# A change to a kernel

A Trainium2 kernel in Tile. Each change is traced through the code before it is run; then its result is given, and at the end why.

## The inputs

From the reference program:

~~~python
kernel_name = 'mk_gnn_ffn_d2_gnn_r16_4c6610'
~~~

The reference program's inputs, by name, type and shape:

~~~text
x: float32 [3125, 256]
src: int32 [103125]
dst: int32 [103125]
L0_gnn_W1: float32 [256, 256]
L0_gnn_al1: float32 [256]
L0_gnn_ar1: float32 [256]
L0_gnn_b1: float32 [256]
L0_gnn_W2: float32 [256, 256]
L0_gnn_al2: float32 [256]
L0_gnn_ar2: float32 [256]
L0_gnn_b2: float32 [256]
L0_gnn_W3: float32 [256, 256]
L0_gnn_al3: float32 [256]
L0_gnn_ar3: float32 [256]
L0_gnn_b3: float32 [256]
L0_ffn_gate_w: float32 [256, 16]
L0_ffn_gate_b: float32 [16]
L0_ffn_w1: float32 [16, 256, 512]
L0_ffn_w2: float32 [16, 256, 512]
L0_ffn_w3: float32 [16, 512, 256]
L1_gnn_W: float32 [256, 256]
L1_gnn_M: float32 [256, 256]
L1_ffn_W1: float32 [256, 1024]
L1_ffn_b1: float32 [1024]
L1_ffn_Wg: float32 [1024, 8]
L1_ffn_bg: float32 [8]
L1_ffn_Wd: float32 [8, 1024, 256]
L1_ffn_bd: float32 [8, 256]
~~~

## The kernel

This version passes the check below. Parts that the changes do not touch are left out, as marked.

~~~python
# ... lines 1 to 4 stand in the diff
from concourse.bass import ds
from concourse.masks import make_identity
from concourse._compat import with_exitstack
F32 = mybir.dt.float32
F16 = mybir.dt.float16
BF16 = mybir.dt.bfloat16
I32 = mybir.dt.int32
U8 = mybir.dt.uint8
F32R = mybir.dt.float32r
AF = mybir.ActivationFunctionType
OP = mybir.AluOpType
AX = mybir.AxisListType
PSUM = bass.MemoryType.PSUM
DRAM = bass.MemoryType.DRAM
P = 128
N = 3125
NT = 25
LAST = N - (NT - 1) * P
NP = NT * P
D = 256
KD = D // P
E = 103125
EP = 125
ET = E // EP
# ... lines 29 to 31 left out
NW = -(-N // W)
# ... lines 33 to 36 left out
CHUNK = 512
# ... lines 38 to 40 left out
    return bass.AP(tensor=ap.tensor, offset=ap.offset, ap=[[0, P], [1, n]])
def build_adjacency(tc, src, dst, ident, ct, neg):
    nc = tc.nc
    with tc.tile_pool(name="edges", bufs=1) as ep, \
         tc.tile_pool(name="erow", bufs=2) as rp:
# ... lines 46 to 49 left out
        key = ep.tile([EP, ET], F32, name="key")
# ... lines 51 to 116 left out
        with tc.tile_pool(name="oh", bufs=2) as op_, \
             tc.tile_pool(name="ctb", bufs=2) as cp, \
             tc.tile_pool(name="acc", bufs=1, space=PSUM) as ap_, \
             tc.tile_pool(name="adjps", bufs=2, space=PSUM) as tp:
# ... lines 121 to 128 left out
                    acc = ap_.tile([P, 4, 512], F32, name="acc")
# ... lines 130 to 193 left out
    ps = pp.tile([P, D], F32, name="ps_m")
# ... lines 195 to 202 left out
def first_max(nc, wp, p, n, e, iota):
    m = wp.tile([P, n], F32, name="fm_m")
    nc.vector.tensor_reduce(m, p, AX.X, OP.max)
    at = wp.tile([P, n, e], F32, name="fm_at")
    nc.vector.tensor_tensor(at, p, m[:, :, None].to_broadcast([P, n, e]), op=OP.is_equal)
    places = iota[:, None, :].to_broadcast([P, n, e])
    nc.vector.tensor_tensor(at, at, places, op=OP.mult)
    i = wp.tile([P, n], F32, name="fm_i")
    nc.vector.tensor_reduce(i, at, AX.X, OP.min)
    hot = wp.tile([P, n, e], F32, name="fm_hot")
# ... lines 213 to 223 left out
def attention_layers(tc, x, ident, eps, ct, neg, src, dst, layers):
    nc = tc.nc
    with tc.tile_pool(name="gw", bufs=1) as cp, tc.tile_pool(name="gh", bufs=2) as hp:
# ... lines 227 to 236 left out
        def fresh():
            h = hp.tile([P, NT, D + 1], F32, name="h")
            nc.gpsimd.memset(h[:, :, D:], 1.0)
            return h, hp.tile([P, NT], F32, name="el"), hp.tile([P, NT], F32, name="er")
# ... lines 241 to 249 left out
        with tc.tile_pool(name="gr", bufs=1) as rp, tc.tile_pool(name="gb", bufs=2) as bp, \
             tc.tile_pool(name="gs", bufs=3) as wp, \
             tc.tile_pool(name="gpt", bufs=3, space=PSUM) as tp, \
# ... lines 253 to 255 left out
            for i in range(3):
# ... lines 257 to 264 left out
                for b in range(NT):
# ... lines 266 to 279 left out
                    acc = op_.tile([P, D + 1], F32, name="acc")
# ... lines 281 to 303 left out
                    yT = wp.tile([P, KD, P], F32, name="yT")
# ... lines 305 to 309 left out
def expert_layer(tc, x, xnT, iota, gate_w, gate_b, w1, w2, w3):
    nc = tc.nc
    with tc.tile_pool(name="e1", bufs=1) as cp, tc.tile_pool(name="ew", bufs=2) as ep, \
# ... lines 313 to 337 left out
        with tc.tile_pool(name="ep1", bufs=3, space=PSUM) as pp, \
             tc.tile_pool(name="ep2", bufs=2, space=PSUM) as po:
# ... lines 340 to 403 left out
    row = cp.tile([nh, P], F32, name="t_b1r")
# ... lines 405 to 407 left out
        ps = pp.tile([P, nh], F32, name="ps_b1")
# ... lines 409 to 465 left out
    before = cp.tile([P, P], BF16, name="before")
    nc.gpsimd.memset(before, 1.0)
    nc.gpsimd.affine_select(before, before, pattern=[[1, P]], compare_op=OP.is_gt, fill=0.0, base=0,
                            channel_multiplier=-1)
# ... lines 470 to 476 left out
    for _ in range(times):
        nc.tensor.matmul(ps, held, rows, start=True, stop=True)
def independent(tc, group, made):
    tc.declare_no_dep(made.ins, group=group, reason="rows of different tokens")
# ... lines 481 to 485 left out
        self.tc, self.ident, self.eps, self.iota, self.rows, self.sums = tc, ident, eps, iota, rows, sums
        self.before, self.every = count
# ... lines 488 to 495 left out
        self.real = cp.tile([P, NT], F32, name="real")
        nc.gpsimd.memset(self.real, 1.0)
        nc.gpsimd.affine_select(self.real, self.real, pattern=[[-P, NT]], compare_op=OP.is_gt, fill=0.0, base=N,
                                channel_multiplier=-1)
# ... lines 500 to 503 left out
        self.first = cp.tile([P, NX0], F32, name="first0")
        nc.gpsimd.iota(self.first, pattern=[[NP, NX0]], base=0, channel_multiplier=0,
                       allow_small_or_imprecise_dtypes=True)
# ... lines 507 to 511 left out
        tiles = range(t0, t0 + n)
# ... lines 513 to 528 left out
                row = rp.tile([P, ROW0], F32, name="row")
# ... lines 530 to 596 left out
        slot = cp.tile([1, SUBS], F32, name="more_slot")
        nc.gpsimd.iota(slot, pattern=[[1, SUBS]], base=0, channel_multiplier=0, allow_small_or_imprecise_dtypes=True)
        last = cp.tile([1, SUBS], F32, name="more_last")
        nc.gpsimd.iota(last, pattern=[[0, SUBS // 2], [SHARE, 2]], base=NX0 * NP, channel_multiplier=0,
                       allow_small_or_imprecise_dtypes=True)
# ... lines 602 to 610 left out
        nc.vector.tensor_tensor(slot, slot, skip, op=OP.subtract)
        nc.vector.tensor_scalar(slot, slot, float(SHARE), float(EACH * P), op0=OP.mult, op1=OP.add)
        nc.vector.scalar_tensor_tensor(slot, expert, float(NP), slot, op0=OP.mult, op1=OP.add)
        nc.vector.tensor_tensor(table[:, 1], slot, last, op=OP.min)
def routed_experts(tc, x, room, ident, rows, sums, places, w1, w2, w3, load):
# ... lines 616 to 618 left out
    with tc.tile_pool(name="rw", bufs=3) as ep, tc.tile_pool(name="rx", bufs=2) as xp, \
         tc.tile_pool(name="rs", bufs=2) as sp, tc.tile_pool(name="ry", bufs=3) as yp, \
         tc.tile_pool(name="rm", bufs=1) as mp, tc.tile_pool(name="rw3", bufs=2) as op_, \
         tc.tile_pool(name="rpt", bufs=2, space=PSUM) as tp, \
         tc.tile_pool(name="rp1", bufs=2, space=PSUM) as pp, \
         tc.tile_pool(name="rp2", bufs=2, space=PSUM) as po:
        def turn(e):
            xs = xp.tile([P, nq, ROW0], F32, name="xs")
            for q, n in ((0, nq),) if e else ((0, 1), (1, 1), (2, nq - 2)):
                at = e * NP + q * P
                nc.sync.dma_start(xs[:, q:q + n], rows[at:at + n * P].rearrange("(q p) f -> p q f", p=P))
            xsT = xp.tile([P, KD, EACH * P], F32, name="xsT")
            for k in range(KD):
                ps = tp.tile([P, EACH * P], F32, name="ps_x")
                for q in range(nq):
                    nc.tensor.transpose(ps[:, q * P:(q + 1) * P], xs[:, q, k * P:(k + 1) * P], ident)
                nc.scalar.copy(xsT[:, k], ps)
            return xs, xsT
        def fetch(e, behind):
            a = ep.tile([P, KD, HID0], F32, name="w1")
            b = ep.tile([P, KD, HID0], F32, name="w2")
            o = op_.tile([P, nh, D], F32, name="w3")
            if 0 < e < 3:
                for to in (a, b, o):
                    nc.gpsimd.tensor_copy(to[:, 0, 0:1], behind)
            dma = (nc.sync if 0 < e < 3 else nc.scalar).dma_start
            dma(a, w1[e].rearrange("(k p) h -> p k h", p=P))
            dma(b, w2[e].rearrange("(k p) h -> p k h", p=P))
            dma(o, w3[e].rearrange("(k p) f -> p k f", p=P))
            return a, b, o
        def first(xsT, a, b):
# ... lines 650 to 661 left out
        def second(e, xs, hid, o, between=None):
            who = xp.tile([P, nq], I32, name="who")
# ... lines 664 to 717 left out
        def second_more(slot, xs, hid, own):
# ... lines 719 to 722 left out
            for half, *_ in own:
                y = yp.tile([P, D], F32, name="y")
                nc.vector.tensor_scalar(y[:SHARE], ps[half], xs[half, D + 1:D + 2], None, op0=OP.mult)
                who = yp.tile([P, 1], I32, name="who1")
                nc.gpsimd.tensor_copy(who[:SHARE], xs[half, D:D + 1])
                nc.gpsimd.indirect_dma_start(
                    out=sums[:, :], out_offset=bass.IndirectOffsetOnAxis(ap=who[:SHARE], axis=0), in_=y[:SHARE],
                    in_offset=None, bounds_check=NP + CAP0 - 1, oob_is_err=True, compute_op=OP.add)
# ... lines 731 to 756 left out
def routed_top1(tc, x, xnT, ident, iota, count, weights, rows, out, over):
    nc = tc.nc
    before, every = count
    (a, b1, (g, fold), gb), (d, bd) = weights
    nh = HID1 // P
    with tc.tile_pool(name="u1", bufs=1) as cp:
        first = cp.tile([P, NX1], F32, name="first")
        nc.gpsimd.iota(first, pattern=[[NP, NX1]], base=0, channel_multiplier=0,
                       allow_small_or_imprecise_dtypes=True)
# ... lines 766 to 768 left out
        real = cp.tile([P, NT], F32, name="real")
        nc.gpsimd.memset(real, 1.0)
        nc.gpsimd.affine_select(real, real, pattern=[[-P, NT]], compare_op=OP.is_gt, fill=0.0, base=N,
                                channel_multiplier=-1)
# ... lines 773 to 779 left out
        rest = cp.tile([1, 1], I32, name="rest")
        end = cp.tile([1, 4, 2 * NX1], F32, name="end")
        nc.vector.memset(end, 0.0)
        with tc.tile_pool(name="uh", bufs=2) as hp, tc.tile_pool(name="uw", bufs=2) as wp, \
             tc.tile_pool(name="ur", bufs=6) as rp, \
# ... lines 785 to 787 left out
             tc.tile_pool(name="upt", bufs=2, space=PSUM) as tp:
            for c in range(0, NP, CHUNK):
# ... lines 790 to 810 left out
                top, hot = first_max(nc, wp, z, nt, NX1, iota)
# ... lines 812 to 831 left out
                for i, (q, t) in enumerate(tiles):
                    row = rp.tile([P, ROW1], F32, name="row")
# ... lines 834 to 858 left out
            slot = cp.tile([1, SLOTS], F32, name="slot")
# ... lines 860 to 874 left out
        def slots(which, pools):
            xp, sp, tp, po = pools
            def multiply(hs, hsT, bias, e):
                ps = po.tile([P, D], F32, name="ps_y")
                for j in range(nh):
                    nc.tensor.matmul(ps, hsT[:, j], d[:, ds(e, 1), j, :].rearrange("p o f -> p (o f)"),
                                     start=(j == 0), stop=(j == nh - 1))
                y = sp.tile([P, D], F32, name="y")
                nc.vector.tensor_tensor(bias, ps, bias, op=OP.add)
                nc.vector.scalar_tensor_tensor(y, bias, hs[:, HID1 + D + 1:], hs[:, HID1:HID1 + D], op0=OP.mult,
                                               op1=OP.add)
                who = sp.tile([P, 1], I32, name="who")
                nc.vector.tensor_copy(who, hs[:, HID1 + D:HID1 + D + 1])
                independent(tc, "out", nc.gpsimd.indirect_dma_start(
                    out=out, out_offset=bass.IndirectOffsetOnAxis(ap=who, axis=0), in_=y, in_offset=None,
                    bounds_check=N - 1, oob_is_err=False))
            ready = None
            for s in which:
                e = nc.values_load(table[0:1, 0, s:s + 1], engines=(mybir.EngineType.PE, mybir.EngineType.SP), min_val=0,
                                   max_val=NX1 - 1, skip_runtime_bounds_check_because="min with the last expert")
# ... lines 895 to 902 left out
                for h in range(0, nh, 4):
# ... lines 904 to 906 left out
                    nc.scalar.copy(hsT[:, h:h + 4], ps)
                if ready:
                    multiply(*ready)
                ready = hs, hsT, bias, e
            multiply(*ready)
        def pools(stack, bufs):
            return [stack.enter_context(tc.tile_pool(name=name, bufs=b, **kw)) for name, b, kw in (
                ("vx", min(4, bufs), {}), ("vs", bufs, {}), ("vpt", min(4, bufs), dict(space=PSUM)),
                ("vpo", min(3, bufs), dict(space=PSUM)))]
        with ExitStack() as stack:
            slots(range(USUAL), pools(stack, 6))
        more = nc.values_load(rest[0:1, 0:1], min_val=0, max_val=1, skip_runtime_bounds_check_because="0 or 1")
        with tc.If(more > 0), ExitStack() as stack:
            slots(range(USUAL, SLOTS), pools(stack, 2))
PAIR = 2 * P
GROUPS = [(c, min(PAIR, N - c)) for c in range(0, N, PAIR)]
LIMIT = 60.0
WARM = 24
# ... lines 925 to 944 stand in the diff
    w, al, ar, b = layers[i]
    we = cp.tile([P, KD, D + 2], F32, name="we")
    at = cp.tile([P, 2, D], F32, name="wa")
    bt = cp.tile([P, D], F32, name="wb")
    if behind is not None:
        for to in (we[:, 0], at[:, 0], at[:, 1], bt):
# ... lines 951 to 964 left out
def counts_of(counts, a):
    n = PAIR if a < len(GROUPS) - 1 else 64
    return counts[:, a * NT * PAIR:a * NT * PAIR + NT * n].rearrange("p (s d) -> p s d", d=n)
def block(big, d=D):
    return big.tile([P, NT * ROW], F32, name="big")[:, :NT * d].rearrange("p (t d) -> p t d", d=d)
class Sources:
    def __init__(self, tc, big, small):
        self.nc = tc.nc
        self.h = block(big, ROW)
        self.rho = self.h[:, :, D + 1]
        self.lr = small.tile([P, 2, NT], F32, name="lr")
# ... lines 976 to 988 stand in the diff
        nc.scalar.activation(self.rho[:r, t:t + n], self.lr[:r, 0, t:t + n], AF.Exp, scale=0.8)
        for i, ps in enumerate(pss):
            nc.scalar.activation(self.h[:r, t + i, :D], ps[:r, :D], AF.Copy, scale=self.h[:r, t + i, D:D + 1])
def dense_attention(tc, dram, counts, x_in, big, ident, eps, layers, src, dst, rows, high, make_router, over, count):
    nc = tc.nc
    with tc.tile_pool(name="dw", bufs=1) as cp, tc.tile_pool(name="dwl", bufs=2) as wl, \
         tc.tile_pool(name="dsm", bufs=2) as small:
        top = cp.tile([P, 4], F32, name="top")
        x = block(big)
        with tc.tile_pool(name="dp", bufs=6) as pmp, tc.tile_pool(name="ds", bufs=2) as sp, \
             tc.tile_pool(name="dpa", bufs=2, space=PSUM) as ap_, \
             tc.tile_pool(name="dpm", bufs=2, space=PSUM) as pp:
            first = ExitStack()
            lp = first.enter_context(tc.tile_pool(name="dl", bufs=1))
# ... lines 1003 to 1006 left out
            now = Sources(tc, big, small)
            ohp = first.enter_context(tc.tile_pool(name="doh", bufs=2))
            kp = first.enter_context(tc.tile_pool(name="dpc", bufs=2, space=PSUM))
            counter = Counter(tc, lp, ohp, locator, counts)
            apart = Apart(tc, cp, dram, locator, *count, ident, top)
            steps = apart.rank(pp, counter.iota_s)
            prepare = {(2, 20): apart.bounds}
            prepare.update({at: lambda: next(steps, None) for at in RANK})
            pairs = [range(-(-c // (BATCH * WIN)), -(-(c + n) // (BATCH * WIN))) for c, n in GROUPS]
# ... lines 1016 to 1018 left out
            def statistics(t0, n):
                for t in range(t0, t0 + n):
                    st = sp.tile([P, 6], F32, name="st")
# ... lines 1022 to 1029 left out
            turned = ap_.tile([P, 2, CHUNK], F32, name="acc")
            made = ap_.tile([P, 2, CHUNK], F32, name="acc")
# ... lines 1032 to 1034 left out
            def turn(a):
                c, n = GROUPS[a]
                xTs = []
                for j, q in enumerate(range(0, n, P)):
                    t, r = (c + q) // P, min(P, n - q)
                    xn = sp.tile([P, D], F32, name=f"y{j}")
                    (nc.gpsimd if j else nc.vector).tensor_scalar(xn, x[:, t], mv[:, t, 0:1], rstd[:, 0, t:t + 1],
                                                                  op0=OP.subtract, op1=OP.mult)
                    to = turned[:, a % 2, j * D:(j + 1) * D]
                    for k in range(KD):
                        nc.tensor.transpose(to[:, k * P:(k + 1) * P], xn[:, k * P:(k + 1) * P], ident)
                    xT = sp.tile([P, KD, P], F32, name=f"yT{j}")
                    nc.scalar.copy(xT, to.rearrange("p (k r) -> p k r", k=KD))
                    xTs.append(xT[:, :, :r])
                return xTs
            statistics(0, EARLY)
            spreads(0, EARLY)
            xTs = turn(0)
# ... lines 1053 to 1055 left out
            for a, (c, n) in enumerate(GROUPS):
                pairs_now = [ahead.pop(0) for _ in range(min(1, len(ahead)) if 2 * a >= EARLY else 0)]
                for pair in pairs_now:
                    counter.make(pair, 0)
                while stats and len(stats) > (NT - EARLY) * (EARLY // 2 - a - 2) // (EARLY // 2 - 1):
                    statistics(stats.pop(0), 1)
# ... lines 1062 to 1064 left out
                later = turn(a + 1) if a + 1 < len(GROUPS) else None
                now.put(pp, c // P, min(P, n), xTs, we, [made[:, a % 2, :D + 2]])
                xTs = later
                for pair in pairs_now:
                    counter.add(kp, pair)
            def terms(now, a):
                c, n = GROUPS[a]
                ps = pp.tile([P, PAIR], F32, name="ps_m")
                for q in range(0, n, P):
                    nc.tensor.transpose(ps[:, q:q + P], now.lr[:, 1, (c + q) // P:(c + q) // P + 1].to_broadcast([P, P]),
                                        ident)
# ... lines 1076 to 1083 stand in the diff
                bt_i = bt
                if last:
                    wp = third.enter_context(tc.tile_pool(name="ro", bufs=2))
                    rp = third.enter_context(tc.tile_pool(name="ror", bufs=4))
                    zp = third.enter_context(tc.tile_pool(name="rop", bufs=1, space=PSUM))
                    router = make_router(third.enter_context(tc.tile_pool(name="roc", bufs=1)))
                    y_out = block(big)
                    nc.gpsimd.memset(y_out[:, NT - 1], 0.0)
                    nxt, we_n = None, None
                else:
                    nxt = Sources(tc, big, small)
                    we_n, bt, products = attention_weights(tc, wl, cp, layers, i + 1, now.rho[:, NT - 1:])
                    products()
                apart_now, now_apart = i == 1, []
                if apart_now:
                    hold = ExitStack()
                    hp = hold.enter_context(tc.tile_pool(name="hp", bufs=1))
                    hq = hold.enter_context(tc.tile_pool(name="hq", bufs=1, space=PSUM))
                    def finished(t, acc, b=bt_i, nxt=nxt, w=we_n):
                        col = hp.tile([P, 1], F32, name="apart_col", bufs=2)
# ... lines 1104 to 1119 stand in the diff
                    tiles = [(q, (c + q) // P, min(P, n - q)) for q in range(0, n, P)]
# ... lines 1121 to 1127 stand in the diff
                        for q, t, r in tiles:
                            xi = sp.tile([P, D], F32, name=f"y{q // P}")
                            nc.sync.dma_start(xi[:r], x_in[t * P:t * P + r])
# ... lines 1131 to 1143 stand in the diff
                                m = min(SOME, NT - s)
                                few = sp.tile([P, SOME, n], F32, name="few")
                                nc.vector.tensor_tensor(few[:, :m], tau[:, None, :n].to_broadcast([P, m, n]),
                                                        now.rho[:, s:s + m, None].to_broadcast([P, m, n]), op=OP.max)
                                nc.vector.tensor_tensor(few[:, :m], few[:, :m], edges[:, s:s + m, :n], op=OP.mult)
                            at = s % 2 * (P // 2)
# ... lines 1150 to 1160 stand in the diff
                        if i == 0 and (a, s) in prepare:
                            prepare[a, s]()
                        if apart_now and (a, s) == (APART, BEGIN):
                            apart.begin(hp, hq, pp, now.lr)
                        if apart_now and (a, s) == (APART, FETCH):
                            for b in range(RING):
                                apart.fetch(b)
                        while now_apart and now_apart[0][0] <= (a - APART) * NT + s:
                            now_apart.pop(0)[1]()
                        if s == 2 and fills:
                            for e in empties:
                                nc.gpsimd.tensor_scalar(e, tau[:, 0:1], 0.0, None, op0=OP.mult)
                        if s % 8 == 2 and fills:
                            fills.pop(0)()
                        if ahead and s % 3 == 0:
                            counter.make(ahead[0], ACT_OH, tau[:, 0:1] if a == 0 and s < 6 else None)
                            ready.append((s + 2, ahead.pop(0)))
                    def divide(tiles=tiles, acc=acc, rest=rest, b=bt_i, last=last):
                        col = sp.tile([P, 2], F32, name="col")
                        nt, r0 = len(tiles), tiles[0][2]
                        weight = acc[:r0, :nt, D]
                        if r0 <= P // 2:
                            both = sp.tile([P, D], F32, name="y1")
                            nc.scalar.copy(both[:r0], acc[P // 2:P // 2 + r0, 0, :D])
                            nc.scalar.copy(col[:r0, 1:], acc[P // 2:P // 2 + r0, 0, D:D + 1])
# ... lines 1186 to 1189 left out
                        nc.vector.reciprocal(col[:r0, :nt], col[:r0, :nt])
                        for j, (q, t, r) in enumerate(tiles):
                            if last:
                                to, add = y_out[:r, t], rest[j][:r]
                            else:
                                y = sp.tile([P, D], F32, name=f"y{j}")
                                rest.append(y)
# ... lines 1197 to 1203 stand in the diff
                        later += [(9 - sooner, norm), (11 - sooner, gate), (14 - sooner, send)]
                    for j, (q, t, r) in enumerate(tiles if not last else []):
                        def onward(j=j, t=t, r=r, rest=rest, nxt=nxt, w=we_n, save=(i == 0)):
                            ps = pp.tile([P, KD, P], F32, name="ps_m")
                            for k in range(KD):
                                nc.tensor.transpose(ps[:, k, :r], rest[j][:r, k * P:(k + 1) * P], ident[:r, :r])
                            yT = sp.tile([P, KD, P], F32, name=f"yT{j}")
                            nc.scalar.activation(yT[:, :, :r], ps[:, :, :r], AF.Relu)
# ... lines 1212 to 1224 stand in the diff
            for _, what in later:
                what()
            router.finish(wp, zp, over)
            ps = pp.tile([4, P], F32, name="ps_m")
            nc.tensor.transpose(ps, top, ident)
            most = cp.tile([4, 1], F32, name="most")
            nc.vector.tensor_reduce(most, ps, AX.X, OP.max)
            ps = pp.tile([1, 4], F32, name="ps_m")
            nc.tensor.transpose(ps, most, ident[:4, :4])
            nc.vector.tensor_reduce(high, ps, AX.X, OP.max)
            third.close()
    return y_out
def normalised(nc, wp, pp, x, t0, n, xnT, ident, eps):
# ... lines 1238 to 1245 left out
    for i in range(n):
        xn = wp.tile([P, D], F32, name="n_xn")
        nc.vector.tensor_scalar(xn, x[:, t0 + i], mv[:, i, 0:1], rstd[:, i:i + 1], op0=OP.subtract, op1=OP.mult)
        ps = pp.tile([P, KD, P], F32, name="ps_n")
        for k in range(KD):
            nc.tensor.transpose(ps[:, k], xn[:, k * P:(k + 1) * P], ident)
        nc.scalar.copy(xnT[:, :, (t0 + i) * P:(t0 + i + 1) * P], ps)
def dense_sum(tc, x, xnT, counts, ws, wm, ident, eps, total):
    nc = tc.nc
    with tc.tile_pool(name="s1", bufs=1) as cp, tc.tile_pool(name="sb", bufs=4) as bp, \
         tc.tile_pool(name="sy", bufs=2) as yp, \
         tc.tile_pool(name="spm", bufs=2, space=PSUM) as mp, tc.tile_pool(name="spo", bufs=2, space=PSUM) as po, \
         tc.tile_pool(name="spt", bufs=2, space=PSUM) as tp:
# ... lines 1259 to 1263 left out
                ps = mp.tile([P, D], F32, name="ps_m")
# ... lines 1265 to 1268 left out
        later = []
        for a, (c, n) in enumerate(GROUPS):
            edges = counts_of(counts, a)
            tiles = [(q, (c + q) // P, min(P, n - q)) for q in range(0, n, P)]
            n += n % 2
            acc = po.tile([P, 2, 2, D], F32, name="acc")
# ... lines 1275 to 1295 left out
        row = cp.tile([P, 1], F32, name="seen_row")
# ... lines 1297 to 1299 left out
        ps = mp.tile([1, 1], F32, name="ps_m")
        nc.tensor.matmul(ps, row, ones, start=True, stop=True)
# ... lines 1302 to 1331 left out
WIN = 5
BATCH = 8
HALF = BATCH // 2
TW = 2
# ... lines 1336 to 1338 left out
ER = 25
NR = E // ER
RE = 11 * ER
NHEAD = 33
PARTS = 5
ROUND = 12582912.0
PW = N // WIN // PARTS
PP = PW + PW % 2
BATCHES = -(-N // (BATCH * WIN))
class Locator:
    def __init__(self, tc, cp, dram, src, dst, ident, room):
        nc = self.nc = tc.nc
        self.ident = ident
        self.room, self.used = room, 7 * NT * PAIR
        self.low = cp.tile([P, BATCHES, BATCH * TW, 2], F16, name="low")
        self.key = cp.tile([P, BATCHES, BATCH * TW, 2], F16, name="key")
# ... lines 1355 to 1358 left out
        whole = self.take(NHEAD * ER, I32)
# ... lines 1360 to 1377 left out
        self.edges = [self.take(2 * RE, I32).rearrange("p (u e) -> p u e", u=2) for _ in range(PARTS)]
        self.work = [self.take(P * TW, F32) for _ in range(3)]
        self.whole = [self.take(P * TW, I32) for _ in range(2)]
        self.less, self.rows = less, rows
        def find(j, pp, behind=None):
# ... lines 1383 to 1398 left out
            for u, (of, name) in enumerate(self.lists):
                if j == PARTS - 1:
# ... lines 1401 to 1406 left out
                    of = self.padded = to
                of = of.rearrange("(t e) -> t e", e=ER)
                nc.gpsimd.indirect_dma_start(
                    out=self.edges[j][:PW, u], out_offset=None, in_=of,
                    in_offset=bass.IndirectOffsetOnAxis(ap=at[:PW], axis=0), bounds_check=NR - 1, oob_is_err=False)
# ... lines 1412 to 1414 left out
        at = self.used
        self.used += -(-size // 4) * 4
        return self.room[:, at:at + size].bitcast(dtype)
    def finish(self, j, pp, behind=None):
        nc, n = self.nc, P * TW
        rel, held, low = (w[:PW] for w in self.work)
# ... lines 1421 to 1430 left out
        nc.vector.tensor_tensor(held, held, rel, op=OP.is_equal)
        nc.vector.scalar_tensor_tensor(rel, high, float(WIN), rel, op0=OP.mult, op1=OP.add)
        nc.vector.scalar_tensor_tensor(rel, rel, 1.0, held, op0=OP.add, op1=OP.mult)
        w0 = j * PW
        for of, to in ((low, self.low), (rel, self.key)):
            ps = pp.tile([P, TW, P], F32, name="ps_m")
# ... lines 1437 to 1444 left out
class Counter:
    def __init__(self, tc, cp, op, at, counts):
        nc = self.nc = tc.nc
        self.low, self.low32, self.key, self.op, self.counts = at.low, at.low32, at.key, op, counts
# ... lines 1449 to 1454 left out
        self.made = {}
        end = GROUPS[-1][1]
        nc.gpsimd.memset(counts_of(counts, len(GROUPS) - 1)[:, :, end:end + end % 2], 0.0)
    def make(self, batch, act, behind=None):
        nc, op = self.nc, self.op
        tiles = TW * min(BATCH, N // WIN - batch * BATCH)
# ... lines 1461 to 1470 left out
        for to, iota, of, i in ((ohk, self.iota_k, self.key, 0), (ohs, self.iota_s, self.low, act)):
# ... lines 1472 to 1477 left out
        self.made[batch] = ohs, ohk
# ... lines 1479 to 1490 left out
    def keep(self, acc, d0, m):
        nc, end = self.nc, d0 + m * WIN
        cut = min(end, (d0 // PAIR + 1) * PAIR)
        whole, part = divmod(cut - d0, WIN)
        to = counts_of(self.counts, d0 // PAIR)
        if whole:
            nc.scalar.copy(to[:, :, d0 % PAIR:d0 % PAIR + whole * WIN].rearrange("p s (u d) -> p u s d", u=whole),
                           acc[:, :whole])
        if part:
            nc.scalar.copy(to[:, :, PAIR - part:PAIR], acc[:, whole, :, :part])
        if cut < end:
            over = counts_of(self.counts, d0 // PAIR + 1)
            rest = (WIN - part) % WIN
            if rest:
                nc.scalar.copy(over[:, :, :rest], acc[:, whole, :, part:])
            after = m - whole - (1 if rest else 0)
            if after:
                nc.scalar.copy(over[:, :, rest:rest + after * WIN].rearrange("p s (u d) -> p u s d", u=after),
                               acc[:, m - after:m])
class Apart:
    def __init__(self, tc, cp, dram, locator, before, every, ident, top):
        nc = self.nc = tc.nc
        self.cp, self.dram, self.locator, self.ident, self.top = cp, dram, locator, ident, top
        self.before, self.every = before, every
        self.ends = cp.tile([P, FEW + 1, 2], F32, name="ends")
        self.key = cp.tile([P, FEW], F32, name="heavy_key")
        self.width = sum(n for _, n in SLOTS_OF)
        self.who = cp.tile([P, self.width], I32, name="apart_who")
        self.table = dram.tile([N, ROW], F32, name="apart_rows")
    def save(self, sources, t, r):
        self.nc.sync.dma_start(self.table[t * P:t * P + r], sources.h[:r, t])
    def bounds(self):
        nc, at, w = self.nc, self.locator, slice(0, PW)
        rel, junk = (at.take(RE, F32) for _ in range(2))
        self.hot = at.take(FEW * P, F32).rearrange("p (t j) -> p t j", j=P)
# ... lines 1526 to 1539 left out
    def rank(self, pp, numbers):
        nc, small = self.nc, self.small
        heavy, upto = (small[:, 18 + j * FEW // 2:18 + (j + 1) * FEW // 2].bitcast(BF16) for j in range(2))
# ... lines 1543 to 1547 left out
        ps = pp.tile([P, FEW], F32, name="ps_m")
        nc.tensor.matmul(ps, self.before, heavy, start=True, stop=False)
        nc.tensor.matmul(ps, self.every, upto, start=False, stop=True)
# ... lines 1551 to 1553 left out
        nc.vector.tensor_tensor(self.key, ps, far, op=OP.add)
# ... lines 1555 to 1562 left out
    def hots(self, to):
        for t in range(FEW):
            self.nc.vector.tensor_scalar(to[:, t], self.numbers, self.key[:, t:t + 1], None, op0=OP.is_equal)
    def collect(self, pp, numbers):
        nc, small = self.nc, self.small
        self.numbers = numbers
        self.hots(self.hot)
        rest = small[:, :2 * FEW].rearrange("p (t u) -> p t u", u=2)
        nc.vector.tensor_scalar(rest[:, :, 0], self.ends[:, :FEW, 0], float(OWN), None, op0=OP.add)
        nc.vector.tensor_scalar(rest[:, :, 1], self.ends[:, :FEW, 1], -float(OWN), None, op0=OP.add)
        yield
        ps = pp.tile([P, 2], F32, name="ps_m")
        for t in range(FEW):
            nc.tensor.matmul(ps, self.hot[:, t], rest[:, t], start=(t == 0), stop=(t == FEW - 1))
        yield
        nc.vector.tensor_copy(self.ends[:, FEW], ps)
        at = small[:, 8:8 + FEW + 1].bitcast(I32)
        nc.vector.tensor_copy(at, self.ends[:, :, 0])
        c = 0
        for t, n in SLOTS_OF:
            nc.gpsimd.indirect_dma_start(
                out=self.who[:, c:c + n], out_offset=None, in_=self.locator.padded.rearrange("(e o) -> e o", o=1),
                in_offset=bass.IndirectOffsetOnAxis(ap=at[:, t:t + 1], axis=0), bounds_check=E, oob_is_err=False)
            c += n
        yield
        nc.vector.tensor_scalar(self.who, self.who, 0, N - 1, op0=OP.max, op1=OP.min)
    def begin(self, hp, hq, pp, lr):
        nc = self.nc
        self.hp, self.hq = hp, hq
        numbers = hp.tile([P, P], F32, name="numbers")
        nc.gpsimd.iota(numbers, pattern=[[1, P]], base=0, channel_multiplier=0, allow_small_or_imprecise_dtypes=True)
        self.numbers = numbers
        hot = hp.tile([P, FEW, P], F32, name="hot")
        self.hots(hot)
        self.back = hp.tile([P, FEW, P], F32, name="hotT")
        ps = pp.tile([P, FEW, P], F32, name="ps_m")
        for t in range(FEW):
            nc.tensor.transpose(ps[:, t], hot[:, t], self.ident)
        nc.scalar.copy(self.back, ps)
        self.tau = hp.tile([P, FEW + 1], F32, name="apart_tau")
        nc.scalar.activation(self.tau[:, :FEW], lr[:, 1, :FEW], AF.Exp, scale=-0.8)
        ps = pp.tile([P, 1], F32, name="ps_m")
        for t in range(FEW):
            nc.tensor.matmul(ps, hot[:, t], self.tau[:, t:t + 1], start=(t == 0), stop=(t == FEW - 1))
        nc.scalar.copy(self.tau[:, FEW:], ps)
        self.real = hp.tile([P, self.width], F32, name="apart_real")
        c = 0
        for t, n in SLOTS_OF:
            nc.vector.tensor_scalar(self.real[:, c:c + n], numbers[:, :n], self.ends[:, t, 1:2], None, op0=OP.is_lt)
            c += n
        self.ring = {}
# ... lines 1614 to 1635 stand in the diff
                state["acc"] = self.hp.tile([P, D + 1], F32, name="apart_acc", bufs=2)
                nc.vector.tensor_scalar(state["acc"], row[:, j, :D + 1], co[:, j:j + 1], None, op0=OP.mult)
            else:
                nc.vector.scalar_tensor_tensor(state["acc"], row[:, j, :D + 1], co[:, j:j + 1], state["acc"],
                                               op0=OP.mult, op1=OP.add)
        def expand(t):
            ps = state["ps"] = self.hq.tile([P, D + 1], F32, name="apart_ps")
            nc.tensor.matmul(ps, self.back[:, t], state["heavy"], start=True, stop=True)
        def gather(t):
# ... lines 1645 to 1665 stand in the diff
    empty0 = cp.tile([P, CAP0 // P, ROW0], F32, name="empty0")
    nc.gpsimd.memset(empty0, 0.0)
    nc.gpsimd.iota(empty0[:, :, D], pattern=[[P, CAP0 // P]], base=SPARE, channel_multiplier=1,
                   allow_small_or_imprecise_dtypes=True)
    empty1 = cp.tile([P, ROW1], F32, name="empty1")
    nc.gpsimd.memset(empty1, 0.0)
    nc.gpsimd.iota(empty1[:, HID1 + D:HID1 + D + 1], pattern=[[0, 1]], base=SPARE, channel_multiplier=1,
                   allow_small_or_imprecise_dtypes=True)
    to = [(rows0[e * NP:e * NP + CAP0].rearrange("(q p) f -> p q f", p=P), empty0) for e in range(NX0)]
    for e in range(NX1):
        for h in (0, CAP1 // 2):
            to.append((rows1[e * NP + h:e * NP + h + CAP1 // 2].rearrange("(q p) f -> p q f", p=P),
                       empty1[:, None, :].to_broadcast([P, CAP1 // 2 // P, ROW1])))
    to.append((rows1[NX1 * NP:], empty1))
    to.append((rows0[NX0 * NP:], empty0[:, 0]))
    return [lambda o=o, i=i: nc.sync.dma_start(o, i) for o, i in to], [empty0[:, 0, 0:1], empty1[:, 0:1]]
@with_exitstack
def routed(ctx: ExitStack, tc: tile.TileContext, i: dict, out: bass.AP, over):
    nc = tc.nc
    const = ctx.enter_context(tc.tile_pool(name="const", bufs=1))
    dram = ctx.enter_context(tc.tile_pool(name="dram", bufs=1, space=DRAM))
    ident, eps, iota = constants(tc, const)
# ... lines 1688 to 1692 left out
    big = ctx.enter_context(tc.tile_pool(name="big", bufs=2))
    early = ctx.enter_context(tc.tile_pool(name="early", bufs=1))
    more = early.tile([1, 3, SUBS], I32, name="more")
    with tc.tile_pool(name="counts", bufs=1) as kp:
        counts = kp.tile([P, NT * ((len(GROUPS) - 1) * PAIR + 64)], U8, name="counts")
# ... lines 1698 to 1700 left out
        with tc.tile_pool(name="s0", bufs=1) as sp:
# ... lines 1702 to 1711 left out
def load_nodes(nc, x, x_in, first=0, end=NT):
# ... lines 1713 to 1719 left out
    ident = const.tile([P, P], F32, name="ident")
# ... lines 1721 to 1731 left out
def general(ctx: ExitStack, tc: tile.TileContext, i: dict, out: bass.AP):
    nc = tc.nc
    const = ctx.enter_context(tc.tile_pool(name="gen", bufs=1))
    dram = ctx.enter_context(tc.tile_pool(name="gend", bufs=1, space=DRAM))
    x, ident, eps, iota = setup(tc, const, i)
# ... lines 1737 to 1783 left out
~~~

## The check

Each version is built for the chip and then run in the instruction-level simulator with its race detector on. The run must end, and the outputs must be finite and agree with the reference within bounds. A version can fail by a data race, a semaphore race, a deadlock, NaN or inf, wrong values, a read of memory that it has not written, or a refusal by the build. The simulator fills memory that was never written with NaN and refuses most reads of bytes that still belong to an earlier tile. Tile gives a tile its slot at its first write; tiles of one tag take their slots in the order in which the code first writes them, while other ready work may be reordered; a deadlock over slots is found when the kernel is built.

## Change 1, to the kernel above

~~~diff
--- before.py
+++ after.py
@@ -1,4 +1,5 @@
 from contextlib import ExitStack
+import math
 import concourse.bass as bass
 import concourse.tile as tile
 from concourse import mybir
@@ -925,20 +926,24 @@
 FIND = [(0, 2), (1, 12), (3, 4), (4, 16)]
 FINISH = [(0, 20), (2, 16), (4, 4), (5, 16)]
 TERMS = 18
+EARLIER = 16
 EARLY = 8
 SOME = 6
 ROW = D + 2
 APART = 2
 FEW = 2 * APART
-OWN = 40
+OWN = 38
 HEAVY = 20
 SLOTS_OF = [(FEW, HEAVY)] + [(t, OWN) for t in range(FEW)]
 BATCH_OF = 4
+BATCHES_OF = [(t, k, min(BATCH_OF, n - k)) for t, n in SLOTS_OF for k in range(0, n, BATCH_OF)]
 RING = 5
-START = 22
-FETCH = 14
-BEGIN = 4
+LANDED = 19.0
+FETCH = 11
+BEGIN = 0
 RANK = [(5, 0), (5, 4), (5, 6), (5, 9), (5, 14), (5, 17), (6, 8)]
+EVERY = 1.31
+STEP, LAST_STEP = 0.976, 0.25
 HELD = 64.0
 def attention_weights(tc, cp, one, layers, i, behind=None):
     nc = tc.nc
@@ -976,13 +981,17 @@
         for to in (self.h[:, NT - 1], self.lr[:, :, NT - 1]):
             self.nc.gpsimd.memset(to, 0.0)
     def put(self, pp, t, r, xTs, w, at=()):
-        nc, n = self.nc, len(xTs)
-        pss = []
+        self.keep(t, r, self.multiply(pp, r, xTs, w, at))
+    def multiply(self, pp, r, xTs, w, at=()):
+        nc, pss = self.nc, []
         for i, xT in enumerate(xTs):
             ps = at[i] if i < len(at) else pp.tile([P, D + 2], F32, name="ps_m")
             for k in range(KD):
                 nc.tensor.matmul(ps[:r], xT[:, k], w[:, k], start=(k == 0), stop=(k == KD - 1))
             pss.append(ps)
+        return pss
+    def keep(self, t, r, pss):
+        nc, n = self.nc, len(pss)
         for i, ps in enumerate(pss):
             nc.vector.tensor_scalar(self.lr[:r, :, t + i], ps[:r, D:], -HELD, HELD, op0=OP.max, op1=OP.min)
         nc.scalar.activation(self.h[:r, t:t + n, D], self.lr[:r, 0, t:t + n], AF.Exp, scale=0.2)
@@ -1076,8 +1085,25 @@
                 tau = sp.tile([P, PAIR], F32, name="tau")
                 nc.scalar.activation(tau[:, :n], ps[:, :n], AF.Exp, scale=-0.8)
                 return tau
+            def onward_steps(at, y, t, r, name, nxt, w, save):
+                held = {}
+                def turn():
+                    ps = pp.tile([P, KD, P], F32, name="ps_m")
+                    for k in range(KD):
+                        nc.tensor.transpose(ps[:, k, :r], y()[:r, k * P:(k + 1) * P], ident[:r, :r])
+                    yT = held["yT"] = sp.tile([P, KD, P], F32, name=name)
+                    nc.scalar.activation(yT[:, :, :r], ps[:, :, :r], AF.Relu)
+                def multiply():
+                    held["ps"] = nxt.multiply(pp, r, [held["yT"][:, :, :r]], w)
+                def keep():
+                    nxt.keep(t, r, held["ps"])
+                    if save:
+                        save.save(nxt, t, r)
+                return [(at, turn), (at + 1, multiply), (at + 4, keep)]
             third = ExitStack()
             later = []
+            tau_next = None
+            now_step = [0]
             fills = []
             for i in range(3):
                 last = i == 2
@@ -1104,16 +1130,12 @@
                         nc.vector.tensor_scalar(col, acc[:, D:], 1e-30, None, op0=OP.max)
                         nc.vector.reciprocal(col, col)
                         nc.vector.scalar_tensor_tensor(acc[:, :D], acc[:, :D], col, b, op0=OP.mult, op1=OP.add)
-                        def on():
-                            ps = pp.tile([P, KD, P], F32, name="ps_m")
-                            for k in range(KD):
-                                nc.tensor.transpose(ps[:, k], acc[:, k * P:(k + 1) * P], ident)
-                            yT = hp.tile([P, KD, P], F32, name="apart_yT")
-                            nc.scalar.activation(yT, ps, AF.Relu)
-                            nxt.put(pp, t, P, [yT], w)
-                        now_apart.insert(0, (now_apart[0][0] + 6 if now_apart else 0, on))
-                        now_apart.sort(key=lambda e: e[0])
+                        later.extend(onward_steps(now_step[0] + 1, lambda: acc, t, P, "yT1", nxt, w, None))
+                        later.sort(key=lambda e: e[0])
                     now_apart += apart.events(finished)
+                order = ExitStack()
+                if apart_now:
+                    order.enter_context(tc.manual_schedule())
                 for a, (c, n) in enumerate(GROUPS):
                     if apart_now and a < APART:
                         continue
@@ -1121,7 +1143,7 @@
                     edges = counts_of(counts, a)
                     ahead = list(pairs[a + 1]) if i == 0 and a + 1 < len(GROUPS) else []
                     ready = []
-                    tau = tau_next if a > (APART if apart_now else 0) else terms(now, a)
+                    tau = tau_next or terms(now, a)
                     acc = ap_.tile([P, 2, CHUNK], F32, name="acc")
                     rest = []
                     if last:
@@ -1131,13 +1153,18 @@
                             nc.gpsimd.tensor_tensor(xi[:r], xi[:r], bt_i[:r], op=OP.add)
                             rest.append(xi)
                     for s in range(NT):
-                        if s == TERMS and a + 1 < len(GROUPS):
-                            tau_next = terms(now, a + 1)
+                        now_step[0] = s
+                        if s == (EARLIER if apart_now else TERMS):
+                            if a + 1 < len(GROUPS):
+                                tau_next = terms(now, a + 1)
+                            else:
+                                tau_next = None if last else terms(nxt, 0 if apart_now else APART)
                         if i == 0 and (a, s) in FINISH:
                             locator.finish(FINISH.index((a, s)) + 1, pp)
                         if i == 0 and (a, s) in FIND:
                             locator.find(FIND.index((a, s)) + 1, kp, tau[:, 0:1])
-                        while later and later[0][0] == s:
+                        later.sort(key=lambda e: e[0])
+                        while later and later[0][0] <= s:
                             later.pop(0)[1]()
                         if n <= P // 2:
                             if s % SOME == 0:
@@ -1150,11 +1177,12 @@
                             nc.tensor.matmul(acc[at:at + n, 0, :D + 1], few[:, s % SOME], now.h[:, s, :D + 1], start=(s < 2),
                                              stop=(s >= NT - 2))
                         else:
+                            of = (s + FEW) % NT if last and a == 0 else s
                             pm = pmp.tile([P, PAIR], F32, name="pm")
-                            nc.vector.scalar_tensor_tensor(pm[:, :n], tau[:, :n], now.rho[:, s:s + 1],
-                                                           edges[:, s, :n], op0=OP.max, op1=OP.mult)
+                            nc.vector.scalar_tensor_tensor(pm[:, :n], tau[:, :n], now.rho[:, of:of + 1],
+                                                           edges[:, of, :n], op0=OP.max, op1=OP.mult)
                             for j, (q, t, r) in enumerate(tiles):
-                                nc.tensor.matmul(acc[:r, j, :D + 1], pm[:, q:q + r], now.h[:, s, :D + 1], start=(s == 0),
+                                nc.tensor.matmul(acc[:r, j, :D + 1], pm[:, q:q + r], now.h[:, of, :D + 1], start=(s == 0),
                                                  stop=(s == NT - 1))
                         while ready and ready[0][0] <= s:
                             counter.add(kp, ready.pop(0)[1])
@@ -1197,7 +1225,8 @@
                                 to, add = y[:r], b[:r]
                             nc.vector.scalar_tensor_tensor(to, acc[:r, j, :D], col[:r, j:j + 1], add, op0=OP.mult,
                                                            op1=OP.add)
-                    sooner = 2 if a == len(GROUPS) - 2 else 0
+                    later = [(at - NT, what) for at, what in later]
+                    sooner = 2 if a == len(GROUPS) - 2 else 5 if i == 0 and a == len(GROUPS) - 1 else 0
                     later.append((8 - sooner, divide))
                     if last:
                         norm, gate, send = router.group(wp, rp, zp, y_out, tiles[0][1], len(tiles))
@@ -1212,13 +1241,21 @@
                             nxt.put(pp, t, r, [yT[:, :, :r]], w)
                             if save:
                                 apart.save(nxt, t, r)
-                        later.append((10 + 3 * j, onward))
+                        if apart_now or sooner == 5:
+                            later += onward_steps(10 + 3 * j - sooner, lambda j=j, rest=rest: rest[j], t, r, f"yT{j}", nxt, we_n,
+                                                  None if apart_now else apart)
+                        else:
+                            later.append((10 + 3 * j, onward))
                     if i == 0 and a == 1:
                         fills, empties = spare_rows(tc, cp, *rows)
                 if i == 0:
                     first.close()
+                for _, what in now_apart:
+                    what()
                 if apart_now:
-                    assert not now_apart
+                    later = [(at - NT, what) for at, what in later]
+                order.close()
+                if apart_now:
                     hold.close()
                 nc.vector.tensor_reduce(top[:, i:i + 1], now.lr, AX.XY, OP.max, apply_absolute_value=True)
                 now = nxt
@@ -1614,22 +1651,24 @@
     def fetch(self, b):
         nc = self.nc
         row = self.hp.tile([P, BATCH_OF, ROW], F32, name="apart_row", bufs=RING)
-        for j in range(BATCH_OF):
-            q = b * BATCH_OF + j
+        q = sum(m for _, _, m in BATCHES_OF[:b])
+        for j in range(BATCHES_OF[b][2]):
             nc.gpsimd.indirect_dma_start(
                 out=row[:, j], out_offset=None, in_=self.table[:, :],
-                in_offset=bass.IndirectOffsetOnAxis(ap=self.who[:, q:q + 1], axis=0), bounds_check=N - 1,
+                in_offset=bass.IndirectOffsetOnAxis(ap=self.who[:, q + j:q + j + 1], axis=0), bounds_check=N - 1,
                 oob_is_err=False)
         self.ring[b] = row
     def events(self, finished):
-        nc, made, g, q = self.nc, [], START, 0
-        batches = self.width // BATCH_OF
+        nc, made = self.nc, []
         state = {}
-        def batch(b, t):
+        def at(q):
+            time, whole = LANDED + EVERY * q, STEP * NT * (len(GROUPS) - 1 - APART)
+            return math.ceil(time / STEP if time < whole else whole / STEP + (time - whole) / LAST_STEP)
+        def batch(b, t, q, m):
             row = state["row"] = self.ring.pop(b)
             co = state["co"] = self.hp.tile([P, BATCH_OF], F32, name="apart_co", bufs=2)
-            nc.vector.scalar_tensor_tensor(co, row[:, :, D + 1], self.tau[:, t:t + 1],
-                                           self.real[:, b * BATCH_OF:(b + 1) * BATCH_OF], op0=OP.max, op1=OP.mult)
+            nc.vector.scalar_tensor_tensor(co[:, :m], row[:, :m, D + 1], self.tau[:, t:t + 1], self.real[:, q:q + m],
+                                           op0=OP.max, op1=OP.mult)
         def slot(j, first):
             row, co = state["row"], state["co"]
             if first:
@@ -1645,21 +1684,21 @@
             acc = state["acc"]
             nc.vector.tensor_tensor(acc, acc, state["ps"], op=OP.add)
             finished(t, acc)
-        for t, n in SLOTS_OF:
-            for k in range(n):
-                b, j = divmod(q, BATCH_OF)
-                if j == 0:
-                    made.append((g, lambda b=b, t=t: batch(b, t)))
-                made.append((g, lambda j=j, first=(k == 0): slot(j, first)))
-                if j == BATCH_OF - 1 and b + RING < batches:
-                    made.append((g, lambda b=b: self.fetch(b + RING)))
-                if t < FEW and k == 20:
-                    made.append((g, lambda t=t: expand(t)))
-                q, g = q + 1, g + 1
-            if t == FEW:
-                made.append((g, lambda: state.update(heavy=state["acc"])))
-            else:
-                made.append((g, lambda t=t: gather(t)))
+        q = 0
+        for b, (t, k, m) in enumerate(BATCHES_OF):
+            made.append((at(q + m), lambda b=b, t=t, q=q, m=m: batch(b, t, q, m)))
+            for j in range(m):
+                made.append((at(q + m + j), lambda j=j, first=(k + j == 0): slot(j, first)))
+            if b + RING < len(BATCHES_OF):
+                made.append((at(q + m + m - 1), lambda b=b: self.fetch(b + RING)))
+            if t < FEW and k == 20:
+                made.append((at(q + m + m - 1), lambda t=t: expand(t)))
+            q += m
+            if k + m == dict(SLOTS_OF)[t]:
+                if t == FEW:
+                    made.append((at(q + m - 1), lambda: state.update(heavy=state["acc"])))
+                else:
+                    made.append((at(q + m - 1), lambda t=t: gather(t)))
         return made
 def spare_rows(tc, cp, rows0, rows1):
     nc = tc.nc
~~~

### Trace

**1. The hunks in order.**
- `import math`.
- Constants: `OWN` 40→38, `FETCH` 14→11, `BEGIN` 4→0, new `BATCHES_OF`, `LANDED`, `EVERY`, `STEP`, `LAST_STEP`, `EARLIER`.
- `Sources.put` is split into `multiply` (PSUM tag `ps_m`) and `keep`.
- New `onward_steps` returns turn, multiply and keep at `at`, `at+1`, `at+4`.
- `finished` queues those steps into `later` in place of `on`.
- `tc.manual_schedule()` is entered for i=1.
- `tau_next` is carried across layers.
- `later` pops with `<=` and is rebased by `NT`.
- `of` rotates the source order in layer 2, group 0.
- `sooner` becomes 5 for layer 0's last group.
- The `now_apart` leftovers are flushed after the loop.
- `fetch` and `events` use `BATCHES_OF`, with batches of 4 or 2.

**2. Do the shapes of uneven batches match?** `width` = 20 + 4·38 = 172. `BATCHES_OF` has 5 batches for the heavy tile and 10 for each of four tiles (nine of 4, one of 2), 45 in all. `fetch(b)` starts at `q = sum(...)`; for the last, q = 170 and m = 2, so columns 170 and 171 are inside `who`. A short batch writes `row[:, 0:2]`. The reader is `row[:, :m, D + 1]` into `co[:, :m]`, and `slot(j)` runs j < m. Nothing unwritten is read. `k == 20` occurs for each 38-slot tile, so `expand` still runs once per tile.

**3. Is `ring` ever popped before it is filled?** The first five fetches are at (2, 11). The first batch is at `at(4)` = ceil(24.24/0.976) = 25. Later, `fetch(b + RING)` follows b's slots in list order, and `now_apart` is consumed from the head only. Times can dip where m changes from 4 to 2 (`at(q+7)` precedes `at(q+6)`), but a dip merely runs late. Order is preserved.

**4. Does every `save` precede the gathers from `table`?** Layer 0's last group has `sooner` 5: divide at 3, turn at 5, multiply at 6, keep with save at 9. These run in layer 1's first group, a=2. `FETCH` 11 comes after 9. Group 11's onward calls run in layer 0, group 12, at 10 and 13. All saves are written first, and the DRAM dependency is the tile's own. `now.h[:, 24]` is read at s=24, after 9. `begin` at (2,0) reads `lr` of tiles 0 to 3, complete since early in layer 0.

**5. Are `tau_next` sources written?** In layer 0 group 12, s=18, `terms(nxt, APART)` reads tiles 4 and 5, kept long before. In layer 1 group 12, s=16, `terms(nxt, 0)` reads tiles 0 and 1, which come from `finished`. Gather of tile 0 is at `at(59)` = ceil(96.29/0.976) = 99, of tile 1 at `at(97)` = 150. Both are kept well before 266. Layer 2's group 0 uses `of` = 4..24, 0..3, with `start` at s=0 and `stop` at s=24, so all 25 tiles are summed once.

**6. Does the second rebase harm?** After layer 1, entries already rebased at the group's end are shifted by 25 again, so divide falls from 8 to -17. All then pop at s=0 of layer 2, in sorted order divide, turn, multiply, keep. Early but ordered: values are right. `hold.close()` precedes them, but tile 24's steps use `sp` and `pp` only.

**7. `apart_acc`, bufs=2.** The heavy sum holds one slot until `expand(3)`, so successive tiles share the other. Tile 0's last read is its turn at 100; tile 1's first slot is at `at(62)` = 103. Tile 1: turn 151, next `at(100)` = 154. Tile 2: turn 202, next `at(138)` = 205. Each release precedes the next first write.

**8. `ps_m`, bufs=2 in pool `dpm`: can three be alive?** The new split keeps a `ps_m` tile alive from multiply (`at+1`) to keep (`at+4`). An ordinary layer 1 group has j=0 at 10, 11, 14 and j=1 at 13, 14, 17. At 13, j=0's product and j=1's turn make two. At 14 the stable sort puts keep of j=0 ahead of multiply of j=1. `terms` at 16 makes two with j=1's product. Tiles 0, 1 and 2 of `apart` finish at s=24, 0 and 1, so their steps end by s=6. No overlap there.

**9. The last apart tile.** After its last increment q=172 and m=2, so gather is at `at(173)`. Time = 19 + 1.31·173 = 245.63. `whole` = 0.976·25·10 = 244, so the result is ceil(250 + 1.63/0.25) = 257. With `(a - APART) * NT + s`, that is a=12, s=7. `finished` reads `now_step[0]` = 7 and queues turn 8, multiply 9, keep 12.

In the same group, group 11's work stands in `later` with `sooner` = 2: j=0 has turn 8, multiply 9, keep 12; j=1 has turn 11, multiply 12, keep 15.

- s=8: both turns; each `ps_m` is freed by its Relu.
- s=9: multiply of j=0 takes slot A; multiply of tile 3 takes slot B. Both stay live until the keeps at s=12.
- s=11: turn of j=1 asks for a third `ps_m`.

**10. Does something free A or B before s=11's turn?** The only readers of A are in `keep`: `tensor_scalar` on `ps[:r, D:]` and the ACT copy `activation(self.h[...], ps[:r, :D], AF.Copy, ...)`. Both are traced at s=12. In between on ACT stands turn j=1's `activation(yT[:, :, :r], ps[:, :, :r], AF.Relu)`. If engine order is traced order, ACT's Relu waits for PE's transposes, they wait for slot A, and A waits for ACT's Copy, which is behind the Relu. The Trainium skill's page on PSUM states that the ScalarE queue is strict FIFO, so the Copy cannot overtake.

With free scheduling, `keep` of j=0 could be placed ahead, being ready. These lines are inside `order.enter_context(tc.manual_schedule())`, closed only after the loop, and that name says that traced order is kept. Its implementation is not printed, so this is the one uncertain link.

**11. Remaining places.** `sp` tag `yT1` is shared by tile 3 and j=1: tile 3's is read at 9, j=1's written at 11, so two bufs suffice. `math` is used only in `at`. The old `on` had run `put` at once, so it had no such lifetime. With `OWN` 38 more nodes need the heavy list; the lines of `bounds` that fill it are left out.

**12. Weighing.** Indices, table order, source order and rebasing close. What remains is three live `ps_m` in two slots at layer 1, group 12, s=11, in a region whose order is fixed by hand. If that order is the traced order, the build should find a slot cycle before any data moves. The forecast is a deadlock, with a pass left possible if the scheduler may still move `keep` ahead.

Verdict before the run: it deadlocks (chance of passing: 36 in 100).

### Result

The version deadlocked.

~~~text
DeadlockException: Deadlock detected!
Tile big_7463 (needed by I-7464, InstMemset from kernel.py::1117) is waiting for a slot of tag 'big' (without tag= or offset=, a tile's tag is its name) of pool 'big' (bufs=2); all of that tag's slots are held by big_5025, big_806.
Tile ps_m_7378 (needed by I-7379, InstMatmult from kernel.py::1093) is waiting for a slot of tag 'ps_m' (without tag= or offset=, a tile's tag is its name) of pool 'dpm' (bufs=2); all of that tag's slots are held by ps_m_7370, ps_m_7373.
If the tiles on a line above must be live at the same time, raise bufs= for their tag or give some of them another tag.
  line 1819, in kernel: with tile.TileContext(nc) as tc:
~~~

## Trying a fix

Steps 9 and 10 found this fault: ps_m_7370 and ps_m_7373 are their two products, and ps_m_7378, needed by I-7379 at line 1093, is the turn of j=1. The wait of big_7463 follows, since big_806 stays held. The keep must come earlier.

~~~diff
--- before.py
+++ after.py
@@ -1100,5 +1100,5 @@
                     if save:
                         save.save(nxt, t, r)
-                return [(at, turn), (at + 1, multiply), (at + 4, keep)]
+                return [(at, turn), (at + 1, multiply), (at + 2, keep)]
             third = ExitStack()
             later = []
~~~

In layer 1, group 12, both products made at s=9 are now read at s=10, so the turn at s=11 finds free slots. Ordinary groups keep at 12 and 15, and layer 0's last group saves at 7, before FETCH 11. PSUM use is unchanged; a third buffer would not fit beside `dpa` and `dpc` in layer 0. The risk left is a fault after s=11 that the stopped build hid, or values with `OWN` 38. Chance of passing: 80 in 100.

The patched version passed the check.

The run confirms that one step between `multiply` and `keep` leaves slots enough; the patched version was not run on a chip. It cures the fault and gives up two of the three steps of gap in every chain of `onward_steps`, also where no chains meet. A third buffer would not fit in layer 0: `dpa` takes two buffers of two banks each, `dpm` two of one bank, and `dpc` with its two buffers at least two banks once it holds a tile, which makes all eight.

## Why change 1 failed

At most two live tiles of the tag: the message gives that limit, and a product counts from its first matmul to its last reader in `keep`. In a layer whose order is fixed by hand, a later reader cannot be moved ahead of an instruction written before it on its own engine to free a slot. Before the change, `on` and `onward` called `put`, which traced the readers directly after the matmuls, so no other chain's turn could come between them.

On a chip. The build stops while the instructions are being ordered, so no program exists and nothing reaches a chip.

The trace in hindsight. The forecast was right, and by the real cause. Steps 9 and 10 decided it, and the counts recompute, 245.63 and 257 among them.

Three slips, two of them in step 6. The first: "tile 24's steps use `sp` and `pp` only". The divide named there also reads `acc` from `ap_`, and keep writes `nxt.h` from `big` and `lr` from `small`. None is from `hp`, so that step's conclusion stands. The second: it calls these entries "already rebased", but they are appended after the group's rebase, so the shift from 8 to -17 is their only one. The third is in step 11, which has lines of `bounds` fill the heavy list: printed lines of `collect` gather it into `who`, by the key that `rank` sets. What is left out there includes how `rank` sets `heavy` and what `bounds` computes.

The deadlock bears out step 10's open link, that traced order is kept, though the body of `manual_schedule` stays unseen. Step 11 left the values with `OWN` 38 open; the failed build could not settle them, and the patched version, with `OWN` still 38, passed on the check's inputs.

To carry over. When one call is split into queued steps under a hand-set order, count per tag the tiles, in PSUM or SBUF, alive between first write and last reader at each point of that order, above all where queued chains meet, and compare with `bufs`.
